# A change to a kernel

A Trainium2 kernel in raw Bass. Each change is traced through the code before it is run; then its result is given, and at the end why.

## The inputs

From the reference program:

~~~python
kernel_name = 'mk_gnn_resnorm_d1_gnn_r32_0fced4'
_drawn_inputs = setup_inputs
def setup_inputs(seed: int=0):
    np.random.seed(seed)
    _w = jnp.asarray
    def _rec_inputs():
        import jax
        import jax.numpy as jnp
        _gk = jax.random.key(seed)
        x = -6.415e-05 + 1 * jax.random.normal(jax.random.fold_in(_gk, 1), (625, 512), jnp.float32)
        _s = jax.random.randint(jax.random.fold_in(_gk, 2), (10000,), 0, 625, jnp.int32)
        _d = jax.random.randint(jax.random.fold_in(_gk, 3), (10000,), 0, 625, jnp.int32)
        _loop = jnp.arange(625, dtype=jnp.int32)
        src = jnp.concatenate([_s, _d, _loop])
        dst = jnp.concatenate([_d, _s, _loop])
        _o = jnp.argsort(dst, stable=True)
        src = src[_o]
        dst = dst[_o]
        edge_type_8 = jax.random.randint(jax.random.fold_in(_gk, 12), (20625,), 0, 8, jnp.int32)
        return (x, src, dst, edge_type_8)
    x, src, dst, edge_type_8 = _rec_inputs()
    def _L0_gnn_setup():
        import jax, jax.numpy as jnp
        import numpy as np
        N = 625
        E = 5000
        D = 512
        R = 8
        key = jax.random.key(seed)
        ks = jax.random.split(key, 8)
        inp = {'input': jax.random.normal(ks[0], (N, D), dtype=jnp.float32), 'heads': jax.random.randint(ks[1], (E,), 0, N), 'tails': jax.random.randint(ks[2], (E,), 0, N), 'rel': jax.random.randint(ks[3], (E,), 0, R), 'W_self': jax.random.normal(ks[4], (D, D), dtype=jnp.float32) * 0.03, 'b_self': jnp.zeros((D,), dtype=jnp.float32), 'W_rel': jax.random.normal(ks[5], (2 * R, D, D), dtype=jnp.float32) * 0.03, 'b_rel': jnp.zeros((2 * R, D), dtype=jnp.float32)}
        return inp
    _L0_gnn_all = _L0_gnn_setup()
    _L0_gnn_in = {k: v for k, v in _L0_gnn_all.items() if k in ('W_self', 'b_self', 'W_rel', 'b_rel')}
    del _L0_gnn_all
    return {'x': x, 'src': src, 'dst': dst, 'edge_type_8': edge_type_8, 'L0_gnn_W_self': _L0_gnn_in['W_self'], 'L0_gnn_b_self': _L0_gnn_in['b_self'], 'L0_gnn_W_rel': _L0_gnn_in['W_rel'], 'L0_gnn_b_rel': _L0_gnn_in['b_rel']}
def setup_inputs(seed=0):
    import zlib
    import numpy as np
    out = dict(_drawn_inputs(seed))
    spreads = {'L0_gnn_b_self': (0.0, 0.379), 'L0_gnn_b_rel': (0.0, 0.1)}
    factors = {}
    for name, (base, spread) in spreads.items():
        noise = np.random.default_rng([zlib.crc32(name.encode()), seed]).standard_normal(out[name].shape)
        drawn = base * np.exp(spread * noise) if base else spread * noise
        out[name] = jnp.asarray(drawn.astype(out[name].dtype))
    for name, factor in factors.items():
        out[name] = (out[name] * factor).astype(out[name].dtype)
    return out
~~~

## The kernel

This version passes the check below. Parts that the changes do not touch are left out, as marked.

~~~python
import concourse.bass as bass
from concourse import mybir
from contextlib import ExitStack
N = 625
D = 512
R = 8
E = 20625
P = 128
NB = (N + P - 1) // P
NP = NB * P
KD = D // P
LASTP = N - (NB - 1) * P
EP = 125
ET = E // EP
CH_T = 11
CHUNKS = 16
CH_E = CH_T * EP
CH_S = CH_E + CH_E % 2
CH_BUF = 8
CH_LAG = 2
SCANS = 4
NO_BUCKET = 200.0
TS = 3
TW = 210
HALVES = CAP_T = 2
CAP = CAP_T * P
BUCKETS = R * NB * TS
COLS = BUCKETS * HALVES
MAX_ROUNDS = (E + CAP - 1) // CAP
SINGLES = 2 * R
SLOTS = 10
G1 = 2
G2 = 4
RB = 3
BPP = 28
BATCHES = (G2 - G1) * BPP
ET_R = BATCHES * RB
RING_B = 7
B_MADE = [3, 3, 3, 3, 3, 3, 3, 3, 4, 0]
B_USED = [0, 3, 3, 3, 3, 3, 3, 3, 3, 4]
assert sum(B_MADE) == sum(B_USED) == BPP and G1 * CH_BUF == CHUNKS and CH_BUF + CH_LAG == 2 * NB
GPR = SINGLES * NB
UPR = R * NB
X_SCALE = 2.0
W_SCALE = 32.0
H_SCALE = X_SCALE * W_SCALE
EPS = 1e-5
P2 = [("a", s) if s < 10 else (("h", (s - 10) // 2) if s % 2 == 0 else ("a", 10 + (s - 11) // 2))
      for s in range(20)]
P1C = [s - 3 if 3 <= s < 18 else None for s in range(20)]
A_STEPS = [(kind, hb) for hb in range(NB) for kind in ("A01", "A2", "T")]
def build(nc, x, xt, src, dst, et, w_self, b_self, w, b, out):
    f32, f16, i32 = mybir.dt.float32, mybir.dt.float16, mybir.dt.int32
    ALU = mybir.AluOpType
    ACT = mybir.ActivationFunctionType
    AX = mybir.AxisListType
    ds = bass.ds
    key_row = nc.dram_tensor("key_row", (CHUNKS, EP, CH_T), f16, kind="Internal").ap()
    ctx = ExitStack()
    with ctx:
        def sb(name, shape, dt):
            return ctx.enter_context(nc.sbuf_tensor(name, shape, dt))
        def sem(name):
            return ctx.enter_context(nc.semaphore(name))
        Hb = sb("Hb", [P, SLOTS, NB, 2, D], f16)
        def slot_f32(s, parts=P):
            return Hb[0:parts, s, :, :, :].rearrange("p m h d -> p (m h d)").bitcast(f32)
        x_stage = slot_f32(6).rearrange("p (k n) -> p k n", k=KD)
        bself = slot_f32(5)[:, 0:D]
        xn = slot_f32(6).rearrange("p (m d) -> p m d", m=NB)
# ... lines 71 to 75 left out
        AB = sb("AB", [P, 2, 2, NB * NP], f16)
        A = [AB[:, p, 0, :].rearrange("p (m n) -> p m n", m=NB) for p in range(2)]
        AT = [AB[:, p, 1, :].rearrange("p (m n) -> p m n", m=NB) for p in range(2)]
        AB_flat = AB[:, :, :, :].rearrange("p a b n -> p (a b n)")
        scan = AB_flat[0:BUCKETS, 0:2 * SCANS * CH_S].bitcast(f32).rearrange("p (c e) -> p c e", c=SCANS)[:, :, 0:CH_E]
        RT_W = 2 * P + COLS
        route = AB_flat[0:EP, 0:RING_B * RB * RT_W].rearrange("p (b t w) -> p b t w", b=RING_B, t=RB)
        XT = sb("XT", [P, KD, 2, NP], f16)
        wf = sb("wf", [P, 2, KD * D], f32)
        whl = sb("whl", [P, 2, 2, KD * D], f16)
        bias = sb("bias", [P, 2, D], f32)
# ... lines 87 to 124 left out
        bank = [ctx.enter_context(nc.psum_tensor(f"bank{i}", [P, 512], f32)) for i in range(8)]
        b_rank, b_total, b_heads, b_tails = bank[6], bank[6][:, ET_R:ET_R + BUCKETS], bank[7], bank[5]
        b_h2, b_a = bank[5], bank[6]
        b_t = bank[7][:, 0:NP // 2].bitcast(f16).rearrange("p (m n) -> p m n", m=NB)
        edges_in = sem("edges_in")
        x_in = [sem(f"x_in{k}") for k in range(KD)]
        bself_in = sem("bself_in")
        w_in = [sem("w_in0"), sem("w_in1")]
        b_in = [sem("b_in0"), sem("b_in1")]
        key_out = sem("key_out")
        key_in = [sem(f"key_in{c}") for c in range(CH_BUF)]
        xn_in = sem("xn_in")
        out_done = sem("out_done")
        const_done = sem("const_done")
        const_step = sem("const_step")
        x_hi = sem("x_hi")
        x_lo = sem("x_lo")
        w_hi = sem("w_hi")
        w_lo = sem("w_lo")
        small = sem("small")
        key_done = sem("key_done")
        h_mm = sem("h_mm")
        h_t = sem("h_t")
        h_hi = sem("h_hi")
        h_lo = sem("h_lo")
        mask_done = sem("mask_done")
        scan_done = sem("scan_done")
        m_done = sem("m_done")
        rank_mm = sem("rank_mm")
        total_done = sem("total_done")
        total_mm = sem("total_mm")
        round_step = sem("round_step")
        rounds_done = sem("rounds_done")
        rounds_read = sem("rounds_read")
        place_step = sem("place_step")
        route_oh = sem("route_oh")
        route_h = sem("route_h")
        route_t = sem("route_t")
        route_mm = sem("route_mm")
        sorted_done = sem("sorted_done")
        a_oh = sem("a_oh")
# ... lines 166 to 179 left out
        def gate(e):
            e.sem_inc(gates, 1)
        def rounds_loop(e):
            reg = e.alloc_register("rounds")
            e.reg_mov(reg, 1)
            return reg
        @block.sync
        def _(sp):
            for k in range(KD):
                sp.dma_start(x_stage[:, k, :], xt[:, k, :]).then_inc(x_in[k], 16)
                sp.dma_start(wf[:, 1, k * D:(k + 1) * D], w_self[:, k * D:(k + 1) * D]).then_inc(x_in[k], 16)
            sp.dma_start(wf[:, 0, :], w[0, :, :]).then_inc(w_in[0], 16)
            sp.dma_start(bself, b_self.to_broadcast([P, D])).then_inc(bself_in, 16)
            reg = rounds_loop(sp)
            def load_w(S, s, slot):
                sp.wait_ge(w_lo, KD * S)
                sp.dma_start(wf[:, slot, :], w[ds(s, 1), :, :].rearrange("a p n -> (a p) n"))\
                    .then_inc(w_in[slot], 16)
            with sp.Fori(0, reg) as rnd:
                with sp.Fori(0, G1) as it:
# ... lines 200 to 214 left out
                load_w(rnd * SINGLES + SINGLES, 0, 0)
                sp.wait_ge(h_mm, rnd * GPR + GPR + NB)
                sp.dma_start(xn[:, 0:NB - 1, :],
                             x[0:(NB - 1) * P, :].rearrange("(m p) d -> p m d", p=P)).then_inc(xn_in, 16)
                sp.dma_start(xn[0:LASTP, NB - 1, :], x[(NB - 1) * P:N, :]).then_inc(xn_in, 16)
                for m in range(NB):
                    sp.wait_ge(o_done, rnd * NB + m + 1)
                    rows = P if m < NB - 1 else LASTP
                    sp.dma_start(out[m * P:m * P + rows, :], o[0:rows, m, :]).then_inc(out_done, 16)
                sp.wait_ge(rounds_done, rnd + 1)
                gate(sp)
                sp.reg_load(reg, rounds_i[0:1, 0:1])
                sp.sem_inc(rounds_read, 1)
                sp.wait_ge(out_done, rnd * (16 * NB) + 16 * NB + 1)
                gate(sp)
        @block.gpsimd
        def _(pool):
            pool.sem_inc(h_lo, 2)
            pool.sem_inc(m_done, SCANS)
            pool.memset(zero_f[:, :], 0.0).then_inc(const_step, 1)
            pool.memset(key[:, CHUNKS - 1, :], NO_BUCKET).then_inc(pads, 1)
            for a in (head1, tail1):
                pool.memset(a[:, ET:ET_R], 0.0).then_inc(pads, 1)
            pool.sem_inc(out_done, 1)
            iota = nc.gpsimd.iota
            iota(iota0[:, :], [[1, 256]], base=0, channel_multiplier=0,
# ... lines 241 to 245 left out
            iota(thresholds[:, :], [[CAP, MAX_ROUNDS]], base=0, channel_multiplier=0,
                 allow_small_or_imprecise_dtypes=True).then_inc(const_done, 1)
            pool.memset(ones[:, :], 1.0).then_inc(const_done, 1)
            pool.memset(zeros[:, :], 0.0).then_inc(const_done, 1)
            pool.memset(offset[:, :], 0.0).then_inc(const_done, 1)
            pool.memset(ident[:, :], 0.0).then_inc(const_step, 1)
            pool.memset(ident_f[:, :], 0.0).then_inc(const_step, 1)
            pool.wait_ge(const_step, 3)
            for m in (ident, ident_f):
                pool.affine_select(out=m[:, :], in_=m[:, :], compare_op=ALU.not_equal, fill=1.0, base=0,
                                   pattern=[[-1, P]], channel_multiplier=1).then_inc(const_done, 1)
            reg = rounds_loop(pool)
            def low(n, slot, gg, m):
                pool.wait_ge(h_hi, n + 1)
                nc.gpsimd.tensor_tensor(Hb[:, ds(slot, 1), m, 1, :].rearrange("p a d -> p (a d)"),
                                        t[:, gg % 2, :],
                                        Hb[:, ds(slot, 1), m, 0, :].rearrange("p a d -> p (a d)"),
                                        ALU.subtract).then_inc(h_lo, 1)
            with pool.Fori(0, reg) as rnd:
                with pool.Fori(0, G1) as it:
                    for gg in range(2 * NB):
                        if gg < CH_BUF:
                            pool.wait_ge(scan_done, rnd * (CHUNKS + 1) + it * CH_BUF + (gg + 2))
                            nc.gpsimd.tensor_tensor(kbuf[:, gg, :], scan[:, gg % SCANS, :], kbuf[:, gg, :],
                                                    ALU.mult).then_inc(m_done, 1)
                        low(rnd * GPR + it * (2 * NB) + gg, it * 2 + gg // NB, gg, gg % NB)
                with pool.Fori(G1, G2) as it:
                    B = 0
                    for gg in range(2 * NB):
                        for _ in range(B_MADE[gg]):
                            pool.wait_ge(route_oh, rnd * BATCHES + it * BPP + (B + 1 - G1 * BPP))
                            j = it * (BPP * RB) + (B * RB - G1 * BPP * RB)
                            nc.gpsimd.tensor_tensor(
                                route[:, B % RING_B, :, P:2 * P], place[:, B % RING_B, :, :],
                                tail1[:, ds(j, RB)].unsqueeze(2).to_broadcast([EP, RB, P]), ALU.mult)\
                                .then_inc(route_t, 1)
                            B += 1
                        low(rnd * GPR + it * (2 * NB) + gg, it * 2 + gg // NB, gg, gg % NB)
                for gg in range(2 * NB):
                    low(rnd * GPR + G2 * 2 * NB + gg, G2 * 2 + gg // NB, gg, gg % NB)
                with pool.Fori(0, R - SLOTS // 2) as g:
                    for gg in range(2 * NB):
                        low(rnd * GPR + g * (2 * NB) + SLOTS * NB + gg, g * 2 + gg // NB, gg, gg % NB)
                pool.wait_ge(rounds_done, rnd + 1)
                gate(pool)
                pool.reg_load(reg, rounds_i[0:1, 0:1])
                pool.sem_inc(rounds_read, 1)
        @block.scalar
        def _(act):
            act.sem_inc(a_ev, 1)
            act.dma_start(si[:, :], src).then_inc(edges_in, 16)
            act.dma_start(di[:, :], dst).then_inc(edges_in, 16)
            act.dma_start(ei[:, :], et).then_inc(edges_in, 16)
            act.dma_start(bias[:, 0, :], b[0:1, :].to_broadcast([P, D])).then_inc(b_in[0], 16)
            act.wait_ge(const_step, 1)
            nc.scalar.activation(sd[:, 0:1], zero_f[:, :], ACT.Sqrt).then_inc(sd_first, 1)
            def split_w(slot, k):
                nc.scalar.activation(whl[:, slot, 0, k * D:(k + 1) * D], wf[:, slot, k * D:(k + 1) * D],
                                     ACT.Copy, scale=W_SCALE).then_inc(w_hi, 1)
            for k in range(KD):
                act.wait_ge(x_in[k], 32)
                nc.scalar.activation(XT[:, k, 0, :], x_stage[:, k, :], ACT.Copy, scale=X_SCALE)\
                    .then_inc(x_hi, 1)
                nc.scalar.activation(whl[:, 1, 0, k * D:(k + 1) * D], wf[:, 1, k * D:(k + 1) * D], ACT.Copy,
                                     scale=W_SCALE).then_inc(x_hi, 1)
                if k == 1:
                    act.wait_ge(key_done, 1)
                    act.dma_start(key_row.rearrange("c p t -> p c t"), key[:, :, :]).then_inc(key_out, 16)
            act.wait_ge(w_in[0], 16)
            for k in range(KD):
                split_w(0, k)
            reg = rounds_loop(act)
            def next_w(S, s, m, slot, k):
                if k == 0:
                    act.wait_ge(w_in[slot], m * 16 + 16)
                    act.wait_ge(h_mm, NB * S)
                split_w(slot, k)
                if k == KD - 1:
                    act.wait_ge(h_t, NB * S)
                    act.dma_start(bias[:, slot, :], b[ds(s, 1), :].to_broadcast([P, D]))\
                        .then_inc(b_in[slot], 16)
            def high(n, slot, gg, m):
                act.wait_ge(h_t, n + NB + 1)
                nc.scalar.activation(Hb[:, ds(slot, 1), m, 0, :].rearrange("p a d -> p (a d)"),
                                     t[:, gg % 2, :], ACT.Copy).then_inc(h_hi, 1)
            def w_turn(rnd, G, gg):
                if gg < KD:
                    next_w(rnd * SINGLES + G * 2 + 1, G * 2 + 1, rnd * R + G, 1, gg)
                if NB <= gg < NB + KD:
                    next_w(rnd * SINGLES + G * 2 + 2, (G * 2 + 2) % SINGLES, rnd * R + G + 1, 0, gg - NB)
            def unit_step(U, kind, hb, par):
                if kind == "A01":
                    act.wait_ge(a_mm, U * 2 + 4)
                    nc.scalar.activation(A[par][:, hb, 0:2 * TW], b_a[:, 0:2 * TW], ACT.Copy)\
                        .then_inc(a_ev, 1)
                if kind == "A2":
                    act.wait_ge(a_mm, U * 2 + 5)
                    nc.scalar.activation(A[par][:, hb, 2 * TW:3 * TW], b_a[:, 0:TW], ACT.Copy)\
                        .then_inc(a_ev, 1)
            with act.Fori(0, reg) as rnd:
                with act.Fori(0, G1) as G:
                    for gg in range(2 * NB):
                        w_turn(rnd, G, gg)
                        high(rnd * GPR + G * (2 * NB) + gg, G * 2 + gg // NB, gg, gg % NB)
                with act.Fori(G1, G2) as G:
                    B = 0
                    for gg in range(2 * NB):
                        w_turn(rnd, G, gg)
                        for _ in range(B_MADE[gg]):
                            act.wait_ge(route_oh, rnd * BATCHES + G * BPP + (B + 1 - G1 * BPP))
                            for i in range(RB):
                                j = G * (BPP * RB) + (B * RB + i - G1 * BPP * RB)
                                last = nc.scalar.activation(
                                    route[:, B % RING_B, i, 0:P], place[:, B % RING_B, i, :], ACT.Copy,
                                    scale=head1[:, ds(j, 1)])
                            last.then_inc(route_h, 1)
                            B += 1
                        high(rnd * GPR + G * (2 * NB) + gg, G * 2 + gg // NB, gg, gg % NB)
                G = G2
                for s in range(20):
                    if s % 2:
                        gg = s // 2
                        w_turn(rnd, G, gg)
                        high(rnd * GPR + G * 2 * NB + gg, G * 2 + gg // NB, gg, gg % NB)
                    if P1C[s] is not None:
                        kind, hb = A_STEPS[P1C[s]]
                        unit_step(rnd * UPR + hb, kind, hb, 0)
                def relation(i, k, par, with_h):
                    for what, j in P2:
                        if what == "a":
                            kind, hb = A_STEPS[j]
                            unit_step(rnd * UPR + (i + 1) * NB + hb, kind, hb, 1 - par)
                        elif with_h:
                            gg = par * NB + j
                            w_turn(rnd, k + SLOTS // 2, gg)
                            high(rnd * GPR + k * (2 * NB) + SLOTS * NB + gg, k * 2 + par, gg, j)
                with act.Fori(0, 3) as k:
                    relation(k * 2, k, 0, True)
                    relation(k * 2 + 1, k, 1, True)
                relation(R - 2, 3, 0, False)
                act.wait_ge(xn_in, rnd * 32 + 32)
                for m in range(NB):
                    rows = P if m < NB - 1 else LASTP
                    nc.scalar.activation(xs[0:rows, m, :], xn[0:rows, m, :], ACT.Copy, scale=H_SCALE)\
                        .then_inc(xs_done, 1)
                for m in range(NB):
                    rows = P if m < NB - 1 else LASTP
                    act.wait_ge(fin_step, rnd * (5 * NB) + m * 5 + 4)
                    nc.scalar.activation(sd[0:rows, m:m + 1], mv[0:rows, m, 1:2], ACT.Sqrt)\
                        .then_inc(sd_done, 1)
                act.wait_ge(b_in[0], rnd * (16 * R) + 16 * R + 16)
                act.wait_ge(rounds_done, rnd + 1)
                gate(act)
# ... lines 399 to 401 left out
        def _(dve):
# ... lines 403 to 407 left out
            def step(ins):
                steps[0] += 1
                ins.then_inc(small, 1)
                dve.wait_ge(small, steps[0])
            def x_part(k):
                dve.wait_ge(x_hi, 2 * k + 2)
                v.scalar_tensor_tensor(XT[:, k, 1, :], x_stage[:, k, :], X_SCALE, XT[:, k, 0, :],
                                       ALU.mult, ALU.subtract)
                v.scalar_tensor_tensor(whl[:, 1, 1, k * D:(k + 1) * D], wf[:, 1, k * D:(k + 1) * D], W_SCALE,
                                       whl[:, 1, 0, k * D:(k + 1) * D], ALU.mult, ALU.subtract)\
                    .then_inc(x_lo, 1)
# ... lines 419 to 434 left out
            step(v.scalar_tensor_tensor(tail1[:, 0:ET], ts_f[:, :], -float(TW), tail1[:, 0:ET], ALU.mult, ALU.add))
            def split_w(n, slot, k):
                dve.wait_ge(w_hi, n * KD + (k + 1))
                v.scalar_tensor_tensor(whl[:, slot, 1, k * D:(k + 1) * D], wf[:, slot, k * D:(k + 1) * D],
                                       W_SCALE, whl[:, slot, 0, k * D:(k + 1) * D],
                                       ALU.mult, ALU.subtract).then_inc(w_lo, 1)
            dve.wait_ge(x_lo, KD)
            dve.sem_inc(w_lo, KD)
            for k in range(KD):
                split_w(0, 0, k)
            dve.wait_ge(bself_in, 16)
            for m in range(NB):
                dve.wait_ge(h_mm, m + 1)
                v.scalar_tensor_tensor(acc[:, m, :], bself, H_SCALE, bank[m][:, :], ALU.mult, ALU.add)\
                    .then_inc(h_t, 1)
            dve.wait_ge(const_done, 9)
            dve.wait_ge(key_done, 1)
            reg = rounds_loop(dve)
            def evacuate(rnd, G, gg, source, shift=0):
                n = rnd * GPR + G * (2 * NB) + (gg + shift)
                if gg % NB == 0:
                    m = rnd * R + G + shift // (2 * NB)
                    dve.wait_ge(b_in[gg // NB], m * 16 + 16)
                dve.wait_ge(h_mm, n + NB + 1)
                dve.wait_ge(h_lo, n + 1)
                v.scalar_tensor_tensor(t[:, gg % 2, :], bias[:, gg // NB % 2, :], H_SCALE, source[:, :],
                                       ALU.mult, ALU.add).then_inc(h_t, 1)
            def w_turn(rnd, G, gg):
                if gg < KD:
                    split_w(rnd * SINGLES + G * 2 + 1, 1, gg)
                if NB <= gg < NB + KD:
                    split_w(rnd * SINGLES + G * 2 + 2, 0, gg - NB)
            def mask_chunk(rnd, it, c):
                dve.wait_ge(key_in[c], rnd * (16 * G1) + it * 16 + 16)
                v.tensor_scalar(kbuf[:, c, :], kbuf[:, c, :], bucket_id[0:BUCKETS, :], None, ALU.is_equal)\
                    .then_inc(mask_done, 1)
            def count_chunk(rnd, it, c):
                C = rnd * CHUNKS + it * CH_BUF + c
                dve.wait_ge(mask_done, C + 1)
                dve.wait_ge(m_done, C + 1)
                dve.wait_ge(scan_done, C + rnd + 1)
                v.tensor_tensor_scan(scan[:, c % SCANS, :], kbuf[:, c, :],
                                     zero_f[0:BUCKETS, :].to_broadcast([BUCKETS, CH_E]),
                                     scan[:, (c - 1) % SCANS, CH_E - 1:CH_E], ALU.add, ALU.add)\
                    .then_inc(scan_done, 1)
            def one_hots(U, u_local, par):
                dve.wait_ge(a_mm, U * 2 + 1)
                T = TS * HALVES
                v.tensor_tensor(ohh[:, par, :, :], iota1[:, 0:P].unsqueeze(1).to_broadcast([P, T, P]),
                                edges[:, 0, ds(u_local * T, T)].unsqueeze(2).to_broadcast([P, T, P]),
                                ALU.is_equal)
                for j in range(T):
                    c = u_local * T + j
                    last = v.tensor_scalar(oht[:, par, j, :], iota1[:, 0:TW], edges[:, 1, ds(c, 1)], None,
                                           ALU.is_equal)
                last.then_inc(a_oh, 1)
            def transposes_out(U, hb, par):
                dve.wait_ge(t_mm, U + 1)
                v.tensor_copy(AT[par][:, :, hb * P:(hb + 1) * P], b_t).then_inc(t_ev, 1)
            with dve.Fori(0, reg) as rnd:
                v.tensor_copy(scan[:, SCANS - 1, CH_E - 1:CH_E], offset[0:BUCKETS, :]).then_inc(scan_done, 1)
                with dve.Fori(0, G1) as it:
                    mask_chunk(rnd, it, 0)
                    count_chunk(rnd, it, 0)
                    for gg in range(2 * NB):
                        evacuate(rnd, it, gg, bank[gg % NB])
                        if gg + 1 < CH_BUF:
                            mask_chunk(rnd, it, gg + 1)
                        w_turn(rnd, it, gg)
                        if gg + 1 < CH_BUF:
                            count_chunk(rnd, it, gg + 1)
                dve.wait_ge(scan_done, rnd * (CHUNKS + 1) + CHUNKS + 1)
                v.tensor_tensor(total[0:BUCKETS, :], scan[:, SCANS - 1, CH_E - 1:CH_E], offset[0:BUCKETS, :],
                                ALU.subtract).then_inc(total_done, 1)
                dve.wait_ge(total_done, rnd + 1)
                v.tensor_scalar(offset[:, :], offset[:, :], -float(CAP), None, ALU.add).then_inc(round_step, 1)
                dve.wait_ge(rank_mm, rnd * CHUNKS + CHUNKS + CH_BUF)
                v.tensor_scalar(half[:, :], b_rank[0:EP, 0:ET_R], float(P + 1), None, ALU.is_ge)\
                    .then_inc(place_step, 1)
                dve.wait_ge(place_step, rnd * 3 + 1)
                v.scalar_tensor_tensor(lo1[:, :], half[:, :], -float(P), b_rank[0:EP, 0:ET_R], ALU.mult, ALU.add)\
                    .then_inc(place_step, 1)
                v.scalar_tensor_tensor(col[:, :], key[:, :, :].rearrange("p c t -> p (c t)")[:, 0:ET_R], float(HALVES),
                                       half[:, :], ALU.mult, ALU.add).then_inc(place_step, 1)
                dve.wait_ge(place_step, rnd * 3 + 3)
                gate(dve)
                with dve.Fori(G1, G2) as it:
                    B = 0
                    for gg in range(2 * NB):
                        for _ in range(B_MADE[gg]):
                            dve.wait_ge(route_mm, rnd * BATCHES + it * BPP + (B + 1 - G1 * BPP))
                            j = it * (BPP * RB) + (B * RB - G1 * BPP * RB)
                            v.tensor_tensor(place[:, B % RING_B, :, :],
                                            iota1[0:EP, 0:P].unsqueeze(1).to_broadcast([EP, RB, P]),
                                            lo1[:, ds(j, RB)].unsqueeze(2).to_broadcast([EP, RB, P]),
                                            ALU.is_equal)
                            for i in range(RB):
                                last = v.tensor_scalar(route[:, B % RING_B, i, 2 * P:RT_W],
                                                       iota0[0:EP, 0:COLS], col[:, ds(j + i, 1)], None,
                                                       ALU.is_equal)
                            last.then_inc(route_oh, 1)
                            B += 1
                        w_turn(rnd, it, gg)
                        evacuate(rnd, it, gg, bank[gg % NB])
                dve.wait_ge(route_mm, rnd * BATCHES + BATCHES + RING_B)
                for p in range(2):
# ... lines 541 to 544 left out
                G = G2
                U = rnd * UPR
# ... lines 547 to 550 left out
                dve.wait_ge(round_step, rnd * 4 + 2)
                v.tensor_scalar(over[:, :], thresholds[:, :], most[0:1, 0:1], None, ALU.is_lt)\
                    .then_inc(round_step, 1)
                dve.wait_ge(round_step, rnd * 4 + 3)
# ... lines 555 to 569 left out
                def relation(i, k, par, with_h):
# ... lines 571 to 574 left out
                    for what, j in P2:
# ... lines 576 to 581 left out
                        elif with_h:
                            gg = par * NB + j
                            evacuate(rnd, k, gg, b_h2, SLOTS * NB)
                            w_turn(rnd, k + SLOTS // 2, gg)
                with dve.Fori(0, 3) as k:
                    relation(k * 2, k, 0, True)
                    relation(k * 2 + 1, k, 1, True)
                relation(R - 2, 3, 0, False)
                def messages(m):
                    dve.wait_ge(out_mm, rnd * NB + m + 1)
                    v.tensor_tensor(acc[:, m, :], acc[:, m, :], bank[m][:, :], ALU.add).then_inc(acc_ev, 1)
                def fin(m, n):
                    dve.wait_ge(fin_step, rnd * (5 * NB) + m * 5 + n)
                def statistics(m):
                    rows = P if m < NB - 1 else LASTP
                    dve.wait_ge(xs_done, rnd * NB + m + 1)
                    dve.wait_ge(acc_ev, rnd * NB + m + 2)
# ... lines 599 to 605 left out
                    fin(m, 3)
                    v.tensor_scalar(mv[0:rows, m, 1:2], mv[0:rows, m, 1:2], EPS * H_SCALE ** 2, None, ALU.add)\
                        .then_inc(fin_step, 1)
                def normalise(m):
                    rows = P if m < NB - 1 else LASTP
                    dve.wait_ge(sd_first, 1)
                    dve.wait_ge(sd_done, rnd * NB + m + 1)
                    v.reciprocal(rstd[0:rows, m:m + 1], sd[0:rows, m:m + 1]).then_inc(fin_step, 1)
                    fin(m, 5)
                    v.tensor_scalar(o[0:rows, m, :], y[0:rows, m, :], mv[0:rows, m, 0:1],
                                    rstd[0:rows, m:m + 1], ALU.subtract, ALU.mult).then_inc(o_done, 1)
                for m in range(NB):
                    messages(m)
                    if m:
                        statistics(m - 1)
                        normalise(m - 1)
                statistics(NB - 1)
                normalise(NB - 1)
                dve.reg_load(reg, rounds_i[0:1, 0:1])
                dve.wait_ge(o_done, rnd * NB + NB)
                dve.wait_ge(round_step, rnd * 4 + 4)
        @block.tensor
        def _(pe):
            pe.sem_inc(rank_mm, CH_BUF)
            pe.sem_inc(route_mm, RING_B)
            pe.sem_inc(a_mm, 3)
            def h_products(dest, m, wslot, part=None):
                mm = []
                for k in range(KD):
                    for xh, wh in ((0, 0), (0, 1), (1, 0)):
                        mm.append((k, xh, wh))
                todo = mm if part is None else mm[part * 6:part * 6 + 6]
                for k, xh, wh in todo:
                    last = nc.tensor.matmul(dest[:, :], XT[:, k, xh, m * P:(m + 1) * P],
                                            whl[:, wslot, wh, k * D:(k + 1) * D],
                                            start=(k, xh, wh) == mm[0], stop=(k, xh, wh) == mm[-1])
                if part != 0:
                    last.then_inc(h_mm, 1)
            for k in range(KD):
                pe.wait_ge(x_lo, k + 1)
                for m in range(NB):
                    for xh, wh in ((0, 0), (0, 1), (1, 0)):
                        last = nc.tensor.matmul(bank[m][:, :], XT[:, k, xh, m * P:(m + 1) * P],
                                                whl[:, 1, wh, k * D:(k + 1) * D],
                                                start=(k, xh, wh) == (0, 0, 0), stop=(k, xh, wh) == (KD - 1, 1, 0))
                    if k == KD - 1:
                        last.then_inc(h_mm, 1)
            pe.wait_ge(const_done, 9)
            reg = rounds_loop(pe)
            def group(n, S, gg, part=None):
                if part != 1:
                    if gg % NB == 0:
                        pe.wait_ge(w_lo, S * KD + 2 * KD)
                    pe.wait_ge(h_t, n + 1)
                h_products(bank[gg % NB], gg % NB, gg // NB, part)
            def unit_step(U, kind, hb, par, up):
                if kind == "A01":
                    pe.wait_ge(a_oh, U + 1)
                    pe.wait_ge(a_ev, U * 2 + 1)
                    for j in range(2 * HALVES):
                        ts = j // HALVES
                        last = nc.tensor.matmul(b_a[:, ts * TW:(ts + 1) * TW], ohh[:, up, j, :], oht[:, up, j, :],
                                                start=j % HALVES == 0, stop=j % HALVES == HALVES - 1)
                    last.then_inc(a_mm, 1)
                if kind == "A2":
                    pe.wait_ge(a_ev, U * 2 + 2)
                    for j in range(2 * HALVES, 3 * HALVES):
                        last = nc.tensor.matmul(b_a[:, 0:TW], ohh[:, up, j, :], oht[:, up, j, :],
                                                start=j % HALVES == 0, stop=j % HALVES == HALVES - 1)
                    last.then_inc(a_mm, 1)
                if kind == "T":
                    pe.wait_ge(a_ev, U * 2 + 3)
                    pe.wait_ge(t_ev, U + 1)
                    for tb in range(NB):
                        last = nc.tensor.transpose(b_t[:, tb, :], A[par][:, hb, tb * P:(tb + 1) * P], ident[:, :])
                    last.then_inc(t_mm, 1)
            with pe.Fori(0, reg) as rnd:
                pe.wait_ge(acc_ev, rnd * NB + 1)
                gate(pe)
                with pe.Fori(0, G1) as it:
                    for gg in range(2 * NB):
                        group(rnd * GPR + it * (2 * NB) + gg, rnd * SINGLES + it * 2 + gg // NB, gg)
                        c = gg - CH_LAG
                        if c < 0:
                            continue
                        pe.wait_ge(m_done, rnd * CHUNKS + it * CH_BUF + (c + 1 + SCANS))
                        tiles = kbuf[:, c, :].rearrange("b (p t) -> b t p", t=CH_T)
                        for i in range(CH_T):
                            last = nc.tensor.matmul(b_rank[0:EP, ds(it * (CH_BUF * CH_T) + c * CH_T + i, 1)],
                                                    tiles[:, i, :], ones[0:BUCKETS, 0:1],
                                                    start=True, stop=True)
                        last.then_inc(rank_mm, 1)
                for dest in (b_heads, b_tails):
                    nc.tensor.matmul(dest[:, 0:COLS], zeros[:, :], whl[:, 0, 0, 0:COLS], start=True, stop=False,
                                     skip_group_check=True)
                with pe.Fori(G1, G2) as it:
                    B = 0
                    for gg in range(2 * NB):
                        group(rnd * GPR + it * (2 * NB) + gg, rnd * SINGLES + it * 2 + gg // NB, gg)
                        for _ in range(B_USED[gg]):
                            n = rnd * BATCHES + it * BPP + (B + 1 - G1 * BPP)
                            pe.wait_ge(route_h, n)
                            pe.wait_ge(route_t, n)
                            for i in range(RB):
                                o_h = route[:, B % RING_B, i, :]
                                nc.tensor.matmul(b_heads[:, 0:COLS], o_h[:, 0:P], o_h[:, 2 * P:RT_W],
                                                 start=False, stop=False, skip_group_check=True)
                                last = nc.tensor.matmul(b_tails[:, 0:COLS], o_h[:, P:2 * P], o_h[:, 2 * P:RT_W],
                                                        start=False, stop=False, skip_group_check=True)
                            last.then_inc(route_mm, 1)
                            B += 1
# ... lines 717 to 720 left out
                G = G2
                for s in range(20):
                    if s == min(s for s in range(20) if P1C[s] is not None):
                        pe.wait_ge(round_step, rnd * 4 + 2)
                    gg = s // 2
                    group(rnd * GPR + G * 2 * NB + gg, rnd * SINGLES + G * 2 + gg // NB, gg, s % 2)
                    if P1C[s] is not None:
                        kind, hb = A_STEPS[P1C[s]]
                        unit_step(rnd * UPR + hb, kind, hb, 0, hb % 2)
                pe.wait_ge(h_t, rnd * GPR + SLOTS * NB + NB)
                for m in range(NB):
                    nc.tensor.matmul(bank[m][:, :], zeros[:, :], whl[:, 0, 0, 0:D], start=True, stop=False,
                                     skip_group_check=True)
                def relation(i, k, slot, par, build_next, with_h):
                    up = (1 + par) % 2
                    pe.wait_ge(t_ev, rnd * UPR + (i + 1) * NB + 1)
                    pe.wait_ge(h_lo, rnd * GPR + (i * 2 + 1) * NB + 2)
                    for s, (what, j) in enumerate(P2):
                        if s == 10:
                            pe.wait_ge(h_lo, rnd * GPR + (i * 2 + 2) * NB + 2)
                        d, nb = s // 10, s % 10 // 2
                        lhs = (AT, A)[d][par]
# ... lines 743 to 754 left out
                        if what == "h" and with_h:
                            if j == 0:
                                pe.wait_ge(w_lo, rnd * (SINGLES * KD) + k * (2 * KD) + (SLOTS + par + 2) * KD)
                            pe.wait_ge(h_t, rnd * GPR + k * (2 * NB) + (SLOTS * NB + par * NB + j + NB))
                            h_products(b_h2, j, par)
                with pe.Fori(0, 3) as k:
# ... lines 761 to 768 left out
def kernel(**inputs):
# ... lines 770 to 773 left out
    def tiles(a):
        return np.ascontiguousarray(np.asarray(a).reshape(EP, ET))
    def weights(a):
        a = np.asarray(a)
        a = np.swapaxes(a, -1, -2).reshape(*a.shape[:-2], KD, P, D)
        return np.ascontiguousarray(np.swapaxes(a, -2, -3).reshape(*a.shape[:-3], P, KD * D))
# ... lines 780 to 796 left out
    args = [nc.dram_tensor(k, v.shape, mybir.dt.from_np(v.dtype), kind="ExternalInput").ap()
            for k, v in arrays.items()]
    out = nc.dram_tensor("out_dram", (N, D), mybir.dt.float32, kind="ExternalOutput").ap()
# ... lines 800 to 803 left out
~~~

## The check

Each version is built for the chip and then run in the instruction-level simulator with its race detector on. The run must end, and the outputs must be finite and agree with the reference within bounds. A version can fail by a data race, a semaphore race, a deadlock, NaN or inf, wrong values, a read of memory that it has not written, or a refusal by the build. The simulator fills memory that was never written with NaN and refuses most reads of bytes that still belong to an earlier tile. The race detector takes semaphore waits and drains, with what follows from them, as order. Queue order serves between TensorE's matmuls and transposes, except in the row-tile case below; on another engine it does not order a compute instruction's write after an earlier compute instruction's read, whatever the distance. It also counts as data races, when nothing orders them, two engines on one PSUM bank and 32-partition quadrant, reads included; two matmuls from different row tiles of one tiling mode into one bank and quadrant; and two Pool instructions in which different Q7 cores both read or both write the same 16 partitions, the cores being counted from each operand's start partition. A wait on an engine's compute instruction covers its earlier compute instructions. Most reads of SBUF or PSUM bytes last written under another tensor's name are refused, padding included.

## Change 1, to the kernel above

~~~diff
--- before.py
+++ after.py
@@ -19,6 +19,8 @@
 CH_BUF = 8
 CH_LAG = 2
 SCANS = 4
+SEED_LEAD = 3
+SEEDS = 2 * NB - SEED_LEAD
 NO_BUCKET = 200.0
 TS = 3
 TW = 210
@@ -144,6 +146,7 @@
         small = sem("small")
         key_done = sem("key_done")
         h_mm = sem("h_mm")
+        h_seed = sem("h_seed")
         h_t = sem("h_t")
         h_hi = sem("h_hi")
         h_lo = sem("h_lo")
@@ -268,7 +271,10 @@
                             pool.wait_ge(scan_done, rnd * (CHUNKS + 1) + it * CH_BUF + (gg + 2))
                             nc.gpsimd.tensor_tensor(kbuf[:, gg, :], scan[:, gg % SCANS, :], kbuf[:, gg, :],
                                                     ALU.mult).then_inc(m_done, 1)
-                        low(rnd * GPR + it * (2 * NB) + gg, it * 2 + gg // NB, gg, gg % NB)
+                        if gg < SEED_LEAD:
+                            low(rnd * GPR + it * (2 * NB) + gg, it * 2 + gg // NB, gg, gg % NB)
+                    pool.wait_ge(h_t, rnd * GPR + it * (2 * NB) + 3 * NB)
+                    pool.sem_inc(h_lo, SEEDS)
                 with pool.Fori(G1, G2) as it:
                     B = 0
                     for gg in range(2 * NB):
@@ -345,8 +351,22 @@
             with act.Fori(0, reg) as rnd:
                 with act.Fori(0, G1) as G:
                     for gg in range(2 * NB):
+                        n = rnd * GPR + G * (2 * NB) + gg
                         w_turn(rnd, G, gg)
-                        high(rnd * GPR + G * (2 * NB) + gg, G * 2 + gg // NB, gg, gg % NB)
+                        if gg < SEEDS:
+                            to = gg + SEED_LEAD
+                            if to % NB == 0 or gg == 0:
+                                act.wait_ge(b_in[to // NB], (rnd * R + G) * 16 + 16)
+                            act.wait_ge(h_t, n + (SEED_LEAD + 1))
+                            nc.scalar.activation(bank[to % NB][:, :], bias[:, to // NB, :], ACT.Copy,
+                                                 scale=H_SCALE).then_inc(h_seed, 1)
+                        if gg < SEED_LEAD:
+                            high(n, G * 2 + gg // NB, gg, gg % NB)
+                        else:
+                            act.wait_ge(h_mm, n + (NB + 1))
+                            nc.scalar.activation(
+                                Hb[:, ds(G * 2 + gg // NB, 1), gg % NB, 0, :].rearrange("p a d -> p (a d)"),
+                                bank[gg % NB][:, :], ACT.Copy).then_inc(h_hi, 1)
                 with act.Fori(G1, G2) as G:
                     B = 0
                     for gg in range(2 * NB):
@@ -497,12 +517,21 @@
                     mask_chunk(rnd, it, 0)
                     count_chunk(rnd, it, 0)
                     for gg in range(2 * NB):
-                        evacuate(rnd, it, gg, bank[gg % NB])
+                        if gg < SEED_LEAD:
+                            evacuate(rnd, it, gg, bank[gg % NB])
                         if gg + 1 < CH_BUF:
                             mask_chunk(rnd, it, gg + 1)
                         w_turn(rnd, it, gg)
                         if gg + 1 < CH_BUF:
                             count_chunk(rnd, it, gg + 1)
+                        if gg >= SEED_LEAD:
+                            n = rnd * GPR + it * (2 * NB) + gg
+                            dve.wait_ge(h_hi, n + 1)
+                            v.tensor_tensor(
+                                Hb[:, ds(it * 2 + gg // NB, 1), gg % NB, 1, :].rearrange("p a d -> p (a d)"),
+                                bank[gg % NB][:, :],
+                                Hb[:, ds(it * 2 + gg // NB, 1), gg % NB, 0, :].rearrange("p a d -> p (a d)"),
+                                ALU.subtract).then_inc(h_t, 1)
                 dve.wait_ge(scan_done, rnd * (CHUNKS + 1) + CHUNKS + 1)
                 v.tensor_tensor(total[0:BUCKETS, :], scan[:, SCANS - 1, CH_E - 1:CH_E], offset[0:BUCKETS, :],
                                 ALU.subtract).then_inc(total_done, 1)
@@ -629,7 +658,7 @@
             pe.sem_inc(rank_mm, CH_BUF)
             pe.sem_inc(route_mm, RING_B)
             pe.sem_inc(a_mm, 3)
-            def h_products(dest, m, wslot, part=None):
+            def h_products(dest, m, wslot, part=None, seeded=False):
                 mm = []
                 for k in range(KD):
                     for xh, wh in ((0, 0), (0, 1), (1, 0)):
@@ -638,7 +667,8 @@
                 for k, xh, wh in todo:
                     last = nc.tensor.matmul(dest[:, :], XT[:, k, xh, m * P:(m + 1) * P],
                                             whl[:, wslot, wh, k * D:(k + 1) * D],
-                                            start=(k, xh, wh) == mm[0], stop=(k, xh, wh) == mm[-1])
+                                            start=(k, xh, wh) == mm[0] and not seeded,
+                                            stop=(k, xh, wh) == mm[-1], skip_group_check=seeded)
                 if part != 0:
                     last.then_inc(h_mm, 1)
             for k in range(KD):
@@ -652,12 +682,15 @@
                         last.then_inc(h_mm, 1)
             pe.wait_ge(const_done, 9)
             reg = rounds_loop(pe)
-            def group(n, S, gg, part=None):
+            def group(n, S, gg, part=None, seed=None):
                 if part != 1:
                     if gg % NB == 0:
                         pe.wait_ge(w_lo, S * KD + 2 * KD)
-                    pe.wait_ge(h_t, n + 1)
-                h_products(bank[gg % NB], gg % NB, gg // NB, part)
+                    if seed is None:
+                        pe.wait_ge(h_t, n + 1)
+                    else:
+                        pe.wait_ge(h_seed, seed)
+                h_products(bank[gg % NB], gg % NB, gg // NB, part, seed is not None)
             def unit_step(U, kind, hb, par, up):
                 if kind == "A01":
                     pe.wait_ge(a_oh, U + 1)
@@ -684,7 +717,9 @@
                 gate(pe)
                 with pe.Fori(0, G1) as it:
                     for gg in range(2 * NB):
-                        group(rnd * GPR + it * (2 * NB) + gg, rnd * SINGLES + it * 2 + gg // NB, gg)
+                        group(rnd * GPR + it * (2 * NB) + gg, rnd * SINGLES + it * 2 + gg // NB, gg,
+                              seed=None if gg < SEED_LEAD
+                              else rnd * (G1 * SEEDS) + it * SEEDS + (gg - SEED_LEAD + 1))
                         c = gg - CH_LAG
                         if c < 0:
                             continue
~~~

### Trace

1. Hunks, in diff order.
- Constants: `SEED_LEAD = 3`, `SEEDS = 2 * NB - SEED_LEAD` = 7.
- New semaphore `h_seed`.
- Pool, first phase (`Fori(0, G1)`): `low` only for gg 0..2, then a wait on `h_t` and `sem_inc(h_lo, SEEDS)`.
- ACT, first phase: for gg 0..6 a seed of `bank[to % NB]` from `bias[:, to // NB, :]` with to = gg + 3. `high` stays for gg 0..2; for gg 3..9 a Copy from the bank to `Hb` high, incrementing `h_hi`.
- DVE, first phase: `evacuate` for gg 0..2; for gg 3..9 a bank-minus-high subtract into `Hb` low, incrementing `h_t`.
- `h_products` gains `seeded`: no `start`, and `skip_group_check`.
- `group` gains `seed`: it waits on `h_seed` instead of `h_t`.
- PE, first phase: passes `seed` for gg 3..9.

2. New operands. The seed is an ACT write of fp32 into PSUM, which is legal. The ACT Copy reads fp32 PSUM and writes fp16 SBUF, also legal. The DVE subtract has one PSUM input and one SBUF input; the Trainium skill's PSUM page forbids only a second tensor input from PSUM. Pool touches no PSUM. No tensor is added, so space does not change.

3. Does a matmul without `start` add onto the seed? By the PSUM page, engine writes leave the written-bits alone, and a matmul without the first flag adds where the bit is set. Bank 3 in round 0 was written by the self product: its k = 0 matmul has `start=(k, xh, wh) == (0, 0, 0)`, over 128 partitions and 512 columns, and the later ones set the same bits. Nothing clears bank 3 afterwards. For to = 5, bank 0 holds group 0's full output, begun with `start`. For it = 1, to = 3, the bits remain set from it = 0. The arithmetic is sound: seed H_SCALE * bias plus product.

4. Is the bank free before it is seeded? The seed waits `h_t >= n + (SEED_LEAD + 1)` = n + 4. `h_t` begins at 5 after the self evacuations, and group g brings it to 6 + g. The previous user of the target bank is group n + 3 - 5 = n - 2, which brings `h_t` to n + 4. Trips:
- n = 0: `h_t >= 4`, bank 3 of the self product has been read.
- n = 2: `h_t >= 6`, group 0 is out of bank 0.
- n = 6 (to = 9, bank 4): `h_t >= 10`, group 4 is out.
- n = 10 (to = 3, bank 3): `h_t >= 14`, group 8 is out.
For seeded groups, `h_t` comes from the DVE subtract, which itself waits `h_hi`, so the ACT read is over as well. No bank conflict arises here.

5. PE counts: gg = 3, it = 0 waits `h_seed >= 1`, and the seed at ACT gg = 0 is the first. gg = 9 waits 7, which is the last. it = 1, gg = 3 waits 8. The counts match, seven per trip.

6. `h_lo`: 2 initially, then 3 + 7 = 10 per trip, as before. Pool's wait is `h_t >= rnd*GPR + it*10 + 15`, reached when group 9 of the trip is out. Could the lump of 7 let DVE at it = 1, gg = 0 overwrite `t[:, 0, :]` while `low` of gg = 2 still reads it? The threshold there is 11, and 2 + 2 + 7 reaches it without that `low`. However, `count_chunk` for c = 7 waits `m_done >= 8`, that is, four Pool products beyond the initial `SCANS` of 4. The fourth is at gg = 3, behind `low(2)` on Pool, and a wait on an engine's compute instruction covers its earlier compute instructions. The order holds.

7. Who writes the bias that each seed reads, and when? The ACT body of one trip is `w_turn(rnd, G, gg)`, then the seed, then the high part. Slot 0: at gg = 0, to = 3, the code waits `b_in[0] >= 16`, met by the preloaded `bias[:, 0, :]`. Slot 1: no preload is printed. Its load is in `next_w`, under `if k == KD - 1:`, with `.then_inc(b_in[slot], 16)`. `w_turn` calls `next_w(..., 1, gg)` for `gg < KD` with k = gg and KD = 512 // 128 = 4. Thus the slot 1 bias DMA is issued at gg = 3.

8. When is `b_in[1]` first waited on by ACT? The condition is `if to % NB == 0 or gg == 0`. By trip at rnd = 0, G = 0:
- gg = 0: to = 3, wait `b_in[0] >= 16`.
- gg = 1: to = 4, no bias wait.
- gg = 2: to = 5, 5 % 5 == 0, to // NB = 1, so wait `b_in[1] >= (0 + 0) * 16 + 16` = 16.
At that point ACT has run `w_turn` for k = 0, 1, 2 only. The DMA that raises `b_in[1]` is issued later by ACT itself, in `w_turn` at gg = 3, behind this wait on the same instruction stream.

9. Can another engine raise `b_in[1]`? Printed increments of `b_in` are the ACT preload of slot 0 and ACT's `next_w`. DVE formerly waited `b_in[1] >= m * 16 + 16` at gg = 5, one load per trip, and ACT's closing wait `rnd * (16 * R) + 16 * R + 16` counts one load per turn for slot 0. Lines 200 to 214 of the SP loop are left out; a second loader there would not fit these counts. ACT therefore stays at gg = 2 for ever.

10. Do the other engines come to rest before any fault? PE groups 0, 1 and 2 run on `h_t` 1 to 3, and groups 3 and 4 on `h_seed` 1 and 2; group 5 needs `w_lo` for slot 1 and seed 3. DVE at gg = 2 evacuates group 2 after `h_lo >= 3`, then at gg = 3 needs `w_hi` for k = 3, which ACT gives after its stuck wait. Pool waits in `low` gg = 2 for `h_hi >= 3`, and ACT's `high` of gg = 2 comes after the wait. All of them stop; SP waits for progress too.

11. Weighing: the seeding arithmetic, the written-bits, bank ordering and `h_lo` counts hold on the printed lines. The bias wait at gg = 2 cannot be met, on every schedule, in the first trip of the first round. No earlier race or illegal operand appears. The forecast is a deadlock.

Verdict before the run: it deadlocks (chance of passing: 3 in 100).

### Result

The version deadlocked.

~~~text
DeadlockException: Deadlock detected!
simulate(): machine quiescent with 6 timeline(s) still parked — deadlock:
  Core 0: ACT waits for an instruction of its own.
  The program has branches, so an instruction said to be still to come may never run.
  Core 0: ACT is stuck at I-1209 (EventSemaphore, just before kernel.py:361): b_in1 (Sem109) is 0 and must be >= 16. ACT I-1229 (DMACopy, kernel.py:331) would add 16, but comes 7 instructions after this wait, on the same engine; 3 more instructions would add to it.
  Core 0: DVE is stuck at I-2927 (TensorScalarPtr, kernel.py:458): w_hi (Sem125) is 7 and must be >= 8. ACT I-1170 (Activation, kernel.py:309) adds 1 on each pass of its loop, and ACT is stuck in that loop at I-1209; 31 more instructions would add to it.
  Core 0: PE is stuck at I-5653 (RegisterAlu, just before kernel.py:668): w_lo (Sem126) is 11 and must be >= 12. DVE I-2865 (TensorScalarPtr, kernel.py:458) adds 1 on each pass of its loop, and DVE is stuck in that loop at I-2927; 31 more instructions would add to it.
  Core 0: PL is stuck at I-8255 (FusedRegOps, just before kernel.py:263): h_hi (Sem132) is 2 and must be >= 3. ACT I-1191 (Activation, kernel.py:335) adds 1 on each pass of its loop, and ACT is stuck in that loop at I-1209; 39 more instructions would add to it.
  Core 0: SP is stuck at I-8234 (FusedRegOps, just before kernel.py:207): rank_mm (Sem137) is 11 and must be >= 12. PE I-5448 (Matmult, kernel.py:729) adds 1 on each pass of its loop, and PE is stuck in that loop at I-5653; 7 more instructions would add to it.
~~~

## Trying a fix

Steps 7 and 8 name the fault: ACT waits for `b_in1` >= 16 while its own DMACopy, I-1229, comes 7 instructions later. The repair must issue that load before gg = 2; `k == 1` does so and keeps the seed's wait.

~~~diff
--- before.py
+++ after.py
@@ -327,5 +327,5 @@
                     act.wait_ge(h_mm, NB * S)
                 split_w(slot, k)
-                if k == KD - 1:
+                if k == 1:
                     act.wait_ge(h_t, NB * S)
                     act.dma_start(bias[:, slot, :], b[ds(s, 1), :].to_broadcast([P, D]))\
~~~

The slot 1 load now goes out at gg = 1, ahead of the wait at gg = 2. Its `h_t >= NB * S` guard still covers the old bias's readers: 5 in the first trip and 15 in the second, where the seed at gg = 1 needs 15 anyway. Slot 0 moves to gg = 6 with 10, also that seed's threshold. Loads per turn stay equal. A fault in the seeded accumulation that the deadlock hid is the main risk; a pass is expected. Chance of passing: 86 in 100.

The patched version passed the check.

The run confirms that issuing the load one step before its wait ends the deadlock, and that the seeded groups then run to the end with outputs within bounds; the patched version was not run on a chip. It cures the fault and keeps every line of the change. As `next_w` is shared, the loads of the later loops move as well, and their `h_t` wait comes before the splits for k = 2 and 3. The load need not go out before gg = 2, as the try says, but only ahead of the wait: by the printed order, testing `k == KD - 2` would also mend it, since `w_turn` precedes the seed (not run).

## Why change 1 failed

An engine that waits for a count which only a later instruction of its own stream can complete never reaches that instruction. The rule comes from program order on one engine, and the message confirms it. In the printed lines of the kernel before the change only DVE's `evacuate` waited on `b_in[1]`, at gg = 5 and on another engine, so ACT could run on to gg = 3. A chip would hang as well: the increment stands behind the wait in ACT's own stream (not run).

The trace in hindsight. The forecast was right. Step 8 decided it, by setting the wait at gg = 2 against the load at gg = 3; step 10's picture of the other engines fits the reported values of `w_hi`, `w_lo` and `h_hi`. Step 9 rested partly on the left-out SP lines. The message settles that doubt: it names an ACT instruction and 3 more, which matches the four printed slot 1 call sites of `w_turn` on ACT. The closures on seeding, bank order and `h_lo` in steps 3 to 6 were hardly tested by the run that deadlocked, in which PE got no further than the seeded groups 3 and 4; the patched version keeps those lines and passes.

To carry over. When a change makes an engine consume a buffer some loop steps earlier than its former reader did, compare the step of each new wait with the step at which the load behind it is issued, above all when the same engine issues that load.
